# A change to a kernel

A Trainium2 kernel in raw Bass. Each change is traced through the code before it is run; then its result is given, and at the end why.

## The inputs

From the reference program:

~~~python
kernel_name = 'mk_flamingo_gated_d2_seqx_r4_aa1a4b'
~~~

The reference program's inputs, by name, type and shape:

~~~text
x: float32 [8, 112, 256]
ctx_1024: float32 [8, 375, 256]
mask_Bx1xSxS2_ik1: int32 [8, 1, 112, 375]
mask_BxSxS2_bk1: bool [8, 112, 375]
g_xattn: float32 [2]
g_ffn: float32 [2]
L0_xattn_Wq: float32 [256, 256]
L0_xattn_bq: float32 [256]
L0_xattn_Wk: float32 [256, 256]
L0_xattn_bk: float32 [256]
L0_xattn_Wv: float32 [256, 256]
L0_xattn_bv: float32 [256]
L0_xattn_Wo: float32 [256, 256]
L0_ffn_Ws1: float32 [256, 1024]
L0_ffn_bs1: float32 [1024]
L0_ffn_Ws2: float32 [512, 256]
L0_ffn_bs2: float32 [256]
L0_ffn_We1: float32 [12, 256, 1536]
L0_ffn_be1: float32 [12, 1536]
L0_ffn_We2: float32 [12, 768, 256]
L0_ffn_be2: float32 [12, 256]
L0_ffn_Wr: float32 [256, 12]
L0_ffn_br: float32 [12]
L1_xattn_Wq: float32 [256, 256]
L1_xattn_Wk: float32 [256, 256]
L1_xattn_Wv: float32 [256, 256]
L1_xattn_Wo: float32 [256, 256]
L1_ffn_Wp: float32 [256, 256]
L1_ffn_bp: float32 [256]
L1_ffn_We: float32 [8, 256, 256]
L1_ffn_be: float32 [8, 256]
L1_ffn_Vg: float32 [8, 256, 64]
~~~

## The kernel

This version passes the check below. Parts that the changes do not touch are left out, as marked.

~~~python
from contextlib import ExitStack
import concourse.bass as bass
from concourse import mybir
F32 = mybir.dt.float32
F32R = mybir.dt.float32r
BF16 = mybir.dt.bfloat16
I32 = mybir.dt.int32
U32 = mybir.dt.uint32
U8 = mybir.dt.uint8
ALU = mybir.AluOpType
ACT = mybir.ActivationFunctionType
AX = mybir.AxisListType
B = 8
S = 112
D = 256
# ... lines 16 to 21 left out
DH = D // H
# ... lines 23 to 29 left out
E0 = 12
HR = 768
HM = HR // 128
HS = 512
SM = HS // 128
TAU = 1.5
SLOT = 200
PIECE = SLOT // 2
ET = 2 * B * S // SLOT + E0
TB = 5
XROWS = ET + 2
ZR = 4
TURN, YTURN = 6, 4
THR = -(-B * S // SLOT)
E1 = 8
R1 = 64
EP = E1 // 2
# ... lines 47 to 57 left out
def constants():
# ... lines 59 to 70 left out
    c[:, C_THR:C_THR + THR] = (np.arange(THR) + 1) * SLOT
# ... lines 72 to 76 left out
def above(eng, sem, value):
    if not isinstance(value, int) or value > 0:
        eng.wait_ge(sem, value)
def hold(eng, sem, value, passed):
    if not isinstance(value, int) or value > 0:
        eng.wait_ge(sem, value)
        eng.sem_inc(passed, 1)
def pairs(eng, body, n=B // 2):
    for u in range(2):
        body(u, u)
    with eng.Fori(1, n - 1) as i:
# ... lines 88 to 93 left out
def at(ap, b):
    return ap[:, b:b + 1] if isinstance(b, int) else ap[:, bass.ds(b, 1)]
# ... lines 96 to 100 left out
class Memory:
# ... lines 102 to 104 left out
    def open_phase(self, nc):
        self.spent, self.live = self.live, (ExitStack(), [])
        stack, handles = self.live
        def sem(name):
            handles.append(stack.enter_context(nc.semaphore(name)))
            return handles[-1]
# ... lines 111 to 118 left out
def build(nc, d, phases=6):
    with ExitStack() as ctx:
        def sb(name, shape, dt=F32, stack=ctx):
            return stack.enter_context(nc.sbuf_tensor(name, shape, dt))
# ... lines 123 to 141 left out
        m.bank = [ctx.enter_context(nc.psum_tensor(f"bank{i}", [128, 512], F32)) for i in range(8)]
        m.passed = ctx.enter_context(nc.semaphore("passed"))
        m.ctx_in = [ctx.enter_context(nc.semaphore(f"ctx{u}_in")) for u in range(2)]
        m.kv_done, m.kv_copied = ctx.enter_context(nc.semaphore("kv_done")), ctx.enter_context(nc.semaphore("kv_copied"))
        m.kh_done, m.kl_done, m.v_zero = (ctx.enter_context(nc.semaphore(n)) for n in ("ctx_kh_done", "ctx_kl_done", "ctx_v_zero"))
        m.keys_out = [ctx.enter_context(nc.semaphore(f"keys{u}_out")) for u in range(2)]
        m.rows_in, m.turned, m.turned_copied = (ctx.enter_context(nc.semaphore(n)) for n in ("slots_in", "slots_turned", "slots_copied"))
        m.contexts_in = ctx.enter_context(nc.semaphore("contexts_in"))
        spent = [ap[:].rearrange("p k n -> p (k n)") for ap in (m.ws1, m.ws2)]
        m.early = [f[:, i * KD * KEYS:(i + 1) * KD * KEYS].rearrange("p (k n) -> p k n", k=KD) for f, i in ((spent[0], 0), (spent[0], 1), (spent[1], 0))]
        m.wo_in = ctx.enter_context(nc.semaphore("wo_in"))
        m.later_in = ctx.enter_context(nc.semaphore("later_in"))
# ... lines 154 to 160 stand in the diff
        silu_attention_phase(nc, d, m)
        if phases > 1:
            with ExitStack() as kv:
                m.ks = sb("ks1", [128, 2, H // 2, EVEN], F32R, kv)
                m.v = sb("v", [KW, B, KT * H // 2, 3, DH], F32, kv)
# ... lines 166 to 168 left out
                m.first_tile = sb("first_tile", [1, E0 + 2], I32, kv)
                m.first_tiles = sb("first_tiles", [1, E0 // 2], I32, kv)
                m.xg_d = nc.dram_tensor("xg", [((1 << TB) + 3) * SLOT, D], F32, kind="Internal").ap()
                m.keys_d = nc.dram_tensor("keys", [B, 2, D, KEYS], F32, kind="Internal").ap()
                m.queries_d = nc.dram_tensor("queries", [2, D, B * S], F32, kind="Internal").ap()
                m.y_d = nc.dram_tensor("y", [((1 << TB) + 1) * SLOT, D], F32, kind="Internal").ap()
# ... lines 175 to 181 stand in the diff
                soft_attention_phase(nc, d, m)
        if phases > 4:
            gated_phase(nc, d, m)
        else:
            with nc.semaphore("x_out") as x_out, nc.Block() as block:
# ... lines 187 to 192 left out
def load_expert_first(eng, d, m, e, u):
    w1_in = m.expert_in[0]
    src = d["L0_ffn_We1"][e:e + 1] if isinstance(e, int) else d["L0_ffn_We1"][bass.ds(e, 1)]
    eng.dma_start(m.w1[:, u, :, :], src.rearrange("a (k p) n -> p (a k) n", p=128)).then_inc(w1_in[u], 16)
def load_expert_rest(eng, d, m, e, u):
    def of(ap):
        return ap[e:e + 1] if isinstance(e, int) else ap[bass.ds(e, 1)]
    b1_in, w2_in = m.expert_in[1:]
    eng.dma_start(m.b1[:, u, :], of(d["be12T"]).rearrange("a p n -> (a p) n")).then_inc(b1_in[u], 16)
    eng.dma_start(m.w2[:, u, :, :], of(d["L0_ffn_We2"]).rearrange("a (k p) n -> p (a k) n", p=128)).then_inc(w2_in[u], 16)
def load_context(sp, d, m, b, u):
# ... lines 204 to 213 stand in the diff
            for t in ((0, 1) if part == 0 else (2,)):
                for k in range(KD):
                    mm = pe.matmul(bank[:KW, (t % 2) * D:(t % 2 + 1) * D], m.ctxT[:, u, k, t * KW:(t + 1) * KW],
                                   m.wv1[:, k, :], start=k == 0, stop=k == KD - 1)
        else:
            above(pe, m.kl_done, 2 * (b - 1) + part - 1)
            for k in range(KD):
                mm = pe.matmul(bank[:, 0:KEYS], m.wk1[:, k, (part - 2) * 128:(part - 1) * 128], m.ctxT[:, u, k, :],
                               start=k == 0, stop=k == KD - 1)
        mm.then_inc(m.kv_done, 1)
def project_halves(pe, m, b, banks, ch, cl, wk, wv, c_split):
    u = b % 2
    pe.wait_ge(c_split, b - 2)
    for part in range(4):
        bank = banks[part]
        if part < 2:
            pe.wait_ge(m.kv_copied, 2 * (b - 1) + part + 1)
            for t in ((0, 1) if part == 0 else (2,)):
# ... lines 232 to 237 left out
        else:
            pe.wait_ge(m.kl_done, 2 * (b - 1) + part - 1)
            n = 0
            for w, c in ((wk[0], ch), (wk[0], cl), (wk[1], ch)):
                for k in range(KD):
                    mm = pe.matmul(bank[:, 0:EVEN], w[:, k, (part - 2) * 128:(part - 1) * 128], c[u][:, k, :],
# ... lines 244 to 246 left out
def copy_context(act, m, b, banks):
# ... lines 248 to 250 left out
    for part in range(2):
        ts = slice(0, 2) if part == 0 else slice(2, 3)
        n = (ts.stop - ts.start) * D
        act.wait_ge(m.kv_done, 4 * b + part + 1)
        dst = m.v[:, b, ts.start * H // 2:ts.stop * H // 2, 0::2, :]
        act.activation(dst, banks[part][:KW, 0:n].rearrange("p (i a r) -> p i a r", a=2, r=DH), ACT.Copy).then_inc(m.kv_copied, 1)
    above(act, m.keys_out[u], 8 * (b - u))
    for k in range(KD):
        act.wait_ge(m.kv_done, 4 * b + 3 + k)
        act.activation(m.khl[:, u, 0, k, :], banks[2 + k][:, 0:KEYS], ACT.Copy).then_inc(m.kh_done, 1)
def low_context(dve, m, b, banks):
    u = b % 2
    for k in range(KD):
        dve.wait_ge(m.kh_done, KD * b + k + 1)
        dve.tensor_tensor(m.khl[:, u, 1, k, :], banks[2 + k][:, 0:KEYS], m.khl[:, u, 0, k, :].bitcast(F32),
# ... lines 266 to 288 left out
def transpose_rows(pe, m, banks, rows_done, turned, turned_copied):
    ring = len(banks)
    for t in range(B):
        pe.wait_ge(rows_done, t + 1)
        above(pe, turned_copied, t - ring + 1)
        for k in range(KD):
            mm = pe.transpose(banks[t % ring][:, k * S:(k + 1) * S], m.xn[:, t, k * 128:(k + 1) * 128], m.ident[:S, :S])
        mm.then_inc(turned, 1)
def copy_turned(act, m, banks, turned, turned_copied):
    for t in range(B):
        act.wait_ge(turned, t + 1)
        act.activation(m.xT[:, :, t * S:(t + 1) * S], banks[t % len(banks)][:, 0:KD * S].rearrange("p (k n) -> p k n", k=KD),
                       ACT.Copy).then_inc(turned_copied, 1)
def silu_attention_phase(nc, d, m):
    sem = m.open_phase(nc)
    with ExitStack() as ctx:
        def sb(name, shape, dt=F32):
            return ctx.enter_context(nc.sbuf_tensor(name, shape, dt))
# ... lines 307 to 330 left out
        q_done, qh_copied, ql_copied, qdh_done, qdl_done = (sem(n) for n in ("q_done", "qh_copied", "ql_copied", "qdh_done", "qdl_done"))
# ... lines 332 to 340 left out
        with nc.Block() as block:
            @block.sync
            def _(sp):
                sp.dma_start(wk[:], d["L0_xattn_WkT"].rearrange("(k p) n -> p k n", p=128)).then_inc(wk_in, 16)
                def context(b, u):
                    hold(sp, v_done, 2 * (b - 1), m.passed)
                    cs = d["ctxT"][b:b + 1] if isinstance(b, int) else d["ctxT"][bass.ds(b, 1)]
                    sp.dma_start(ctxT[:, u, :, :], cs.rearrange("a (k p) n -> p (a k) n", p=128)).then_inc(ctx_in[u], 16)
                    hold(sp, keep_done, b - 1, m.passed)
                    ms = d["mask0"][b:b + 1] if isinstance(b, int) else d["mask0"][bass.ds(b, 1)]
                    sp.dma_start(maskr[:, u, :, :], ms.rearrange("a (t p) q -> p (a t) q", p=KW)).then_inc(mask_in[u], 16)
                def stack_low(b, u):
                    hold(sp, kl_done, KD * (b + 1), m.passed)
# ... lines 354 to 367 left out
            def _(pool):
# ... lines 369 to 372 left out
                pool.wait_ge(ql_copied, NQ)
# ... lines 374 to 391 left out
            def _(act):
# ... lines 393 to 407 left out
                def high_keys(b, u):
                    for k in range(KD):
                        act.wait_ge(k_done, KD * b + k + 1)
                        for a in range(2):
                            rows = slice(64 * a, 64 * a + 64)
                            ins = act.activation(ks[rows, u, 2 * k + a, :], m.bank[3 + k][rows, 0:KEYS], ACT.Identity, bias=bk[rows, k:k + 1])
                        ins.then_inc(kh_done, 1)
                def spread_high(b, u):
                    above(act, score_done, C * (b - 1))
                    q = q2[:, 0, :, b * S:(b + 1) * S] if isinstance(b, int) else q2[:, 0, :, bass.ds(b * S, S)]
# ... lines 418 to 420 left out
                def spread_low(b, u, js):
                    if js[0] == 0:
                        hold(act, score_done, C * (b - 1), m.passed)
                    q = q2[:, 1, :, b * S:(b + 1) * S] if isinstance(b, int) else q2[:, 1, :, bass.ds(b * S, S)]
# ... lines 425 to 430 left out
                for n in range(2 * NQ):
                    act.wait_ge(q_done, n + 1)
                    act.activation(q2[:, 0, n % NQ, (n // NQ) * 4 * S:(n // NQ + 1) * 4 * S], m.bank[n % 3][:, 0:4 * S],
                                   ACT.Identity, bias=bq[:, n % NQ:n % NQ + 1]).then_inc(qh_copied, 1)
                    if n == NQ - 1:
                        act.wait_ge(qh_copied, NQ)
                        spread_high(0, 0)
                def silu_batch(b, u):
                    for c in range(C):
# ... lines 440 to 443 left out
                        if c == KT - 1 and not known(b, B - 1):
                            if known(b, 0):
                                act.wait_ge(ql_copied, 2 * NQ)
# ... lines 447 to 453 left out
            def _(dve):
# ... lines 455 to 471 left out
                def low_keys(b, u):
                    for k in range(KD):
                        dve.wait_ge(kh_done, KD * b + k + 1)
                        for a in range(2):
                            rows = slice(64 * a, 64 * a + 64)
# ... lines 477 to 482 left out
                for n in range(2 * NQ):
                    if n == NQ:
                        copy_values(0, 0)
                    dve.wait_ge(qh_copied, n + 1)
                    half = slice((n // NQ) * 4 * S, (n // NQ + 1) * 4 * S)
                    dve.scalar_tensor_tensor(out=q2[:, 1, n % NQ, half], in0=m.bank[n % 3][:, 0:4 * S], scalar=bq[:, n % NQ:n % NQ + 1],
                                             in1=q2[:, 0, n % NQ, half].bitcast(F32), op0=ALU.add, op1=ALU.subtract).then_inc(ql_copied, 1)
# ... lines 490 to 515 left out
            def _(pe):
# ... lines 517 to 538 left out
                for n in range(2 * NQ):
# ... lines 540 to 545 left out
                    above(pe, ql_copied, n - 2)
# ... lines 547 to 550 left out
                    mm.then_inc(q_done, 1)
                pe.wait_ge(m.wo_in, 16)
                def scores(b, u, g):
# ... lines 554 to 557 left out
                    for t in range(KT):
                        c = g * KT + t
                        if known(b, 0) and c < 3:
                            pe.wait_ge(ql_copied, (7, 8, 8)[c])
                        above(pe, silu_done, C * b + c - 2)
                        for part in range(2):
                            mm = pe.matmul(m.bank[c % 3][:KW, 0:4 * S], ks[:, u, g, t * KW:(t + 1) * KW],
                                           qd[:, u, part, g, :, :], start=part == 0, stop=part == 1)
# ... lines 566 to 604 left out
def route_phase(nc, d, m):
    sem = m.open_phase(nc)
    wr, br, ws1, bs1, ws2, bs2, ys, wts, pos, xg_d = m.wr, m.br, m.ws1, m.bs1, m.ws2, m.bs2, m.ys, m.wts, m.pos, m.xg_d
    with ExitStack() as ctx:
        def sb(name, shape, dt=F32):
            return ctx.enter_context(nc.sbuf_tensor(name, shape, dt))
        zeros = sb("zeros", [PIECE, ZR * D])
# ... lines 612 to 617 left out
        gap, ex, den = sb("gap", [S, B]), sb("ex", [S, B]), sb("den", [S, B])
# ... lines 619 to 623 left out
        over, tiles = sb("over", [128, E0, THR]), sb("tiles", [128, E0])
        low, start, end = sb("low", [128, E0, E0]), sb("start", [128, E0]), sb("end", [128, E0])
        base, picked, posf = sb("base", [S, B, E0]), sb("picked", [S, 2, B, E0]), sb("posf", [S, 2, B])
        zero_done, zero_out, scattered = sem("rzero_done"), sem("rzero_out"), sem("scattered")
        row_stat, row_mv, row_dev, row_rstd, rows_done, turned, turned_copied = (sem("r" + n) for n in
# ... lines 629 to 635 stand in the diff
        with nc.Block() as block:
            @block.sync
            def _(sp):
                load_expert_first(sp, d, m, 0, 0)
                load_expert_rest(sp, d, m, 0, 0)
                sp.wait_ge(zero_done, 1)
                xz = xg_d[SLOT:(XROWS + 1) * SLOT, :].rearrange("(c p r) n -> c p (r n)", p=PIECE, r=ZR)
                for c in range(2 * XROWS // ZR):
                    sp.dma_start(xz[c], zeros[:]).then_inc(zero_out, 16)
                load_expert_first(sp, d, m, 1, 1)
                load_expert_rest(sp, d, m, 1, 1)
                for b in range(2):
# ... lines 648 to 665 stand in the diff
                for t in range(B):
                    for c in range(2):
                        pool.indirect_dma_start(out=xg_d, out_offset=bass.IndirectOffsetOnAxis(ap=pos[:, c, t:t + 1], axis=0),
                                                in_=m.xn[:, t, :], in_offset=None).then_inc(scattered, 16)
                pool.wait_ge(scattered, 16 * 2 * B)
            @block.scalar
            def _(act):
# ... lines 673 to 677 left out
                act.activation(ex[:], gap[:], ACT.Exp).then_inc(ex_done, 1)
# ... lines 679 to 685 left out
            def _(dve):
                count = [0]
                def then(ins):
                    ins.then_inc(step, 1)
                    count[0] += 1
                    dve.wait_ge(step, count[0])
# ... lines 692 to 698 left out
                dve.memset(run[:, 0, :], float(SLOT)).then_inc(both_done, 1)
# ... lines 700 to 719 left out
                then(dve.tensor_scalar(den[:], ex[:], 1.0, None, ALU.add))
                then(dve.reciprocal(wts[:, 0, :], den[:]))
                then(dve.tensor_tensor(wts[:, 1, :], ex[:], wts[:, 0, :], ALU.mult))
# ... lines 723 to 733 left out
                then(dve.tensor_tensor(end[:], start[:], tiles[:], ALU.add))
                then(dve.tensor_tensor(base[:], m.bank[7][:S, 128:128 + B * E0].rearrange("p (t e) -> p t e", t=B),
                                       run[:S, 0:B, :], ALU.add))
                then(dve.scalar_tensor_tensor(out=base[:], in0=spread_over(start[:S, :], 1, B), scalar=float(SLOT), in1=base[:],
                                              op0=ALU.mult, op1=ALU.add))
                then(dve.tensor_tensor(picked[:], hot[:], spread_over(base[:], 1, 2), ALU.mult))
                then(dve.tensor_reduce(posf[:], picked[:], AX.X, ALU.add))
                dve.tensor_copy(pos[:], posf[:]).then_inc(pos_done, 1)
                hidden_rows(1)
# ... lines 743 to 749 stand in the diff
                for n in range(2, 2 * SM):
                    hidden_rows(n)
                for t in range(B):
                    dve.wait_ge(y_done, t + 1)
                    dve.tensor_tensor(ys[:, t, :], m.bank[t % 2][:S, 0:D], bs2[:], ALU.add).then_inc(y_copied, 1)
            @block.tensor
            def _(pe):
                def second_values():
                    pe.wait_ge(m.ctx_in[1], 16)
                    for part in range(2):
                        if part == 1:
                            pe.wait_ge(m.kv_copied, 1)
                        for t in ((0, 1) if part == 0 else (2,)):
                            for k in range(KD):
                                mm = pe.matmul(banks1[part][:KW, (t % 2) * D:(t % 2 + 1) * D], m.ctxT[:, 1, k, t * KW:(t + 1) * KW],
# ... lines 765 to 773 left out
                project_context(pe, m, 0, m.bank[2:6])
# ... lines 775 to 783 left out
                def hidden(n):
                    above(pe, act_done, n - 1)
                    half, part = n // SM, n % SM
                    for a in range(2):
                        for k in range(KD):
                            mm = pe.matmul(m.bank[2 + 2 * (n % 2) + a][:, 0:4 * S],
                                           ws1[:, k, (a * SM + part) * 128:(a * SM + part + 1) * 128],
# ... lines 791 to 812 left out
def load_slots(eng, m, j):
    rows = m.xg_d[(j + 1) * SLOT:(j + 2) * SLOT, :] if isinstance(j, int) else m.xg_d[bass.ds(j * SLOT + SLOT, SLOT), :]
    eng.dma_start(m.xg[:], rows.rearrange("(a p) n -> p a n", p=PIECE)).then_inc(m.rows_in, 16)
def turn_slots(pe, m, j):
    pe.wait_ge(m.rows_in, 16 * j + 16)
    above(pe, m.turned_copied, j)
    for k in range(KD):
        for a in range(2):
            mm = pe.transpose(m.bank[TURN][:, k * SLOT + a * PIECE:k * SLOT + (a + 1) * PIECE], m.xg[:, a, k * 128:(k + 1) * 128],
                              m.ident[:PIECE, :PIECE])
    mm.then_inc(m.turned, 1)
def copy_turned_slots(act, m, j):
    act.wait_ge(m.turned, j + 1)
    act.activation(m.xgT[:], m.bank[TURN][:, 0:KD * SLOT].rearrange("p (k n) -> p k n", k=KD), ACT.Copy).then_inc(m.turned_copied, 1)
    load_slots(act, m, j + 1)
def expert_phase(nc, d, m):
    sem = m.open_phase(nc)
    with ExitStack() as ctx:
        def sb(name, shape, dt=F32):
# ... lines 832 to 837 stand in the diff
        yT_copied, y_turned = sem("eyT_copied"), sem("ey_turned")
        w1_in, b1_in, w2_in = m.expert_in
        m.y_out = y_out
        def experts(eng, expert, tile, after=None):
            def pair(i, more):
                three = eng.value_load(m.first_tiles[0:1, bass.ds(i, 1)], min_val=0, max_val=(1 << 3 * TB) - 1)
                bounds = [three & (1 << TB) - 1, (three >> TB) & (1 << TB) - 1, three >> 2 * TB]
                for u in range(2):
                    expert(i, u)
                    with eng.Fori(bounds[u], bounds[u + 1]) as j:
# ... lines 848 to 850 left out
            with eng.Fori(0, E0 // 2 - 1) as i:
                pair(i, True)
            pair(E0 // 2 - 1, False)
        with nc.Block() as block:
            @block.sync
            def _(sp):
                sp.sem_inc(y_out, 16)
# ... lines 858 to 861 left out
                def store(j, u):
                    hold(sp, y_copied, j + 1, m.passed)
                    sp.dma_start(m.y_d[bass.ds(j * SLOT, SLOT), :].rearrange("(a p) n -> p a n", p=PIECE), y[:]).then_inc(y_out, 16)
                def rest(i, u, end):
                    hold(sp, yT_copied, end + 1, m.passed)
                    load_expert_rest(sp, d, m, 2 * i + u + 2, u)
# ... lines 868 to 879 stand in the diff
                for t in range(B):
                    pool.wait_ge(m.shared_added, t + 1)
                    pool.tensor_tensor(m.x[:, t, :], m.ys[:, t, :], m.x[:, t, :], ALU.add).then_inc(m.shared_added, 1)
                for b in range(2):
                    pool.wait_ge(m.keys_out[b], 16)
                    for c in range(4):
                        pool.wait_ge(m.turned_copied, 4 * b + c + 2)
# ... lines 887 to 892 stand in the diff
                    for c in range(C):
                        act.wait_ge(g_done, C * j + c + 1)
                        act.wait_ge(act_done, C * j + c + 1)
                        for i in range(2):
                            ins = act.activation(gel[:, c, i, :], m.bank[2 * c + 1][:, i * SLOT:(i + 1) * SLOT], ACT.Gelu,
# ... lines 898 to 900 left out
                experts(act, lambda i, u: hold(act, b1_in[u], 16 * i + 16, m.passed), gelus,
                        lambda i, u, end: load_expert_first(act, d, m, 2 * i + u + 2, u))
                end = act.value_load(m.first_tile[0:1, E0:E0 + 1], min_val=1, max_val=ET)
                hold(act, m.rows_in, 16 * end + 32, m.passed)
            @block.vector
            def _(dve):
                dve.sem_inc(act_done, C)
                def rows(j):
                    dve.wait_ge(y_turned, j + 1)
                    dve.wait_ge(y_out, 16 * j + 16)
                    dve.tensor_copy(y[:], m.bank[YTURN][:PIECE, 0:2 * D].rearrange("p (a n) -> p a n", a=2)).then_inc(y_copied, 1)
                def multiply(j, u):
                    rows(j)
                    for c in range(C):
# ... lines 915 to 917 left out
                        for i in range(2):
                            ins = dve.scalar_tensor_tensor(out=act_e[:, 2 * c + i, :], in0=m.bank[2 * c][:, i * SLOT:(i + 1) * SLOT],
# ... lines 920 to 923 left out
                    dve.tensor_tensor(yT[:], m.bank[7][:, 0:KD * SLOT].rearrange("p (k n) -> p k n", k=KD),
                                      spread_over(m.b1[:, u, 2 * HM:2 * HM + KD], 2, SLOT), ALU.add).then_inc(yT_copied, 1)
                def biases(i, u):
                    hold(dve, b1_in[u], 16 * i + 16, m.passed)
                experts(dve, biases, multiply)
                rows(dve.value_load(m.first_tile[0:1, E0:E0 + 1], min_val=1, max_val=ET))
            @block.tensor
            def _(pe):
                pe.sem_inc(y_done, 1)
                def turn_back(j):
                    pe.wait_ge(yT_copied, j + 1)
                    for o in range(KD):
                        for a in range(2):
                            mm = pe.transpose(m.bank[YTURN][:PIECE, a * D + o * 128:a * D + (o + 1) * 128], yT[:, o, a * PIECE:(a + 1) * PIECE],
                                              m.ident)
                    mm.then_inc(y_turned, 1)
                def tile(j, u):
                    pe.wait_ge(m.turned_copied, j + 1)
                    for c in range(C):
# ... lines 943 to 945 left out
                        for a, done in ((1, g_done), (0, h_done)):
                            for i in range(2):
                                part = a * HM + 2 * c + i
                                for k in range(KD):
                                    mm = pe.matmul(m.bank[2 * c + a][:, i * SLOT:(i + 1) * SLOT], m.w1[:, u, k, part * 128:(part + 1) * 128],
# ... lines 951 to 955 left out
                    for k in range(HM):
                        if k % 2 == 0:
                            pe.wait_ge(act_done, C * (j + 1) + k // 2 + 1)
                        for o in range(KD):
                            mm = pe.matmul(m.bank[7][:, o * SLOT:(o + 1) * SLOT], m.w2[:, u, k, o * 128:(o + 1) * 128], act_e[:, k, :],
                                           start=k == 0 and o == 0, stop=k == HM - 1 and o == KD - 1)
                    mm.then_inc(y_done, 1)
                def weights(i, u):
                    pe.wait_ge(w1_in[u], 16 * i + 16)
# ... lines 965 to 970 stand in the diff
    with ExitStack() as ctx:
        def sb(name, shape, dt=F32):
            return ctx.enter_context(nc.sbuf_tensor(name, shape, dt))
        ks = m.ks
        qs = sb("qs1", [128, 2, KD, B * S], F32R)
# ... lines 976 to 985 left out
        least = sb("least", [S, PR])
        rsum, rinv = sb("hsum", [S, 2, H]), sb("hinv", [S, 2, H])
        rT = m.xe_last[:H, 0:2 * S].rearrange("p (u n) -> p u n", u=2)
        got = [sem(f"got{t}") for t in range(B)]
        added = sem("added")
        row_stat, row_mv, row_dev, row_rstd, rows_done, turned, turned_copied = (sem(n + "1") for n in
            ("row_stat", "row_mv", "row_dev", "row_rstd", "rows_done", "turned", "turned_copied"))
        q_done, qh_copied, ql_copied, queries_out = (sem(n + "1") for n in ("q_done", "qh_copied", "ql_copied", "queries_out"))
        qd_zero = sem("qd_zero1")
        ks_in, qd_in = [sem("ks1_in0"), sem("ks1_in1")], [sem("qd1_in0"), sem("qd1_in1")]
        mask_in = [sem("mask1_in0"), sem("mask1_in1")]
        bias_done, score_done, max_done, exp_done = (sem(n + "1") for n in
            ("bias_done", "score_done", "max_done", "exp_done"))
        pT_done, pT_copied, pTa_copied, pv_done = sem("pT_done1"), sem("pT_copied1"), sem("pTa_copied1"), sem("pv_done1")
        rinv_done, rT_done, rT_copied, rb_done, norm_done = (sem(n + "1") for n in
# ... lines 1001 to 1012 left out
        first = [flat[1][:, q * 4 * S:(q + 1) * 4 * S] for q in range(EP)]
        second = [flat[0][:, KD * E1 * R1:KD * E1 * R1 + 4 * S], m.xe_last[:]] + [
            ap[:].rearrange("p k n -> p (k n)")[:, 0:4 * S] for ap in (m.wk1, m.wv1)]
        m.xe = [first, second]
# ... lines 1017 to 1024 left out
        HB = B // 2
# ... lines 1026 to 1028 left out
        ch, cl = ([qs[:, a, :, u * 4 * S:u * 4 * S + EVEN] for u in range(2)] for a in range(2))
# ... lines 1030 to 1032 left out
        def wait_probs_copied(eng, b, h):
            if h < 0:
                b, h = b - 1, h + H
            if isinstance(b, int) and b < 0:
                return
            if h in AH:
                eng.wait_ge(pTa_copied, len(AH) * b + AH.index(h) + 1)
            else:
# ... lines 1041 to 1047 stand in the diff
                    first = 32 * c + DH * a
                    eng.dma_start(qd[first:first + DH, u, a::2, :].bitcast(F32), rows[a]).then_inc(landed, 16)
        with nc.Block() as block:
            @block.sync
            def _(sp):
                def read_keys(b):
                    u = b % 2
                    sp.wait_ge(m.keys_out[u], 8 * (b - u) + 16)
                    for c in range(4):
                        sp.dma_start(ks[32 * c:32 * c + 32, u, :, 0:KEYS].bitcast(F32),
                                     m.keys_d[b, c % 2].rearrange("(i r) n -> r i n", r=32)).then_inc(ks_in[u], 16)
                def read_mask(b):
# ... lines 1060 to 1068 stand in the diff
                sp.dma_start(m.ctxT[:, 1, :, :], d["ctxT"][7].rearrange("(k p) n -> p k n", p=128)).then_inc(m.ctx_in[1], 16)
                store_keys(sp, m, 2)
                sp.wait_ge(got[0], 32)
                for b in range(2):
# ... lines 1073 to 1084 stand in the diff
                    read_queries(sp, b, range(4), qd_in[b % 2])
                    read_mask(b)
                sp.wait_ge(m.kv_done, 4 * B)
                sp.dma_start(m.vg, d["VgT"].rearrange("(k p) n -> p k n", p=128)).then_inc(vg_in, 16)
                for q in range(EP - 1):
# ... lines 1090 to 1092 left out
            def _(pool):
                for u in range(2):
                    for part in (ch, cl):
                        pool.memset(part[u][:, :, KEYS:EVEN].bitcast(F32), 0.0).then_inc(even_zero, 1)
                end = pool.value_load(m.first_tile[0:1, E0:E0 + 1], min_val=1, max_val=ET)
                hold(pool, m.y_out, 16 * end + 32, m.passed)
                for t in range(B):
                    for c in range(2):
                        pool.indirect_dma_start(out=yg[:, c, t, :], out_offset=None, in_=m.y_d[0:(ET + 2) * SLOT, :],
                                                in_offset=bass.IndirectOffsetOnAxis(ap=m.pos[:, c, t:t + 1], axis=0)).then_inc(got[t], 16)
# ... lines 1103 to 1115 left out
                pool.wait_ge(ql_copied, 2 * KD)
# ... lines 1117 to 1124 left out
            def _(act):
                def half_rows_deviations(half):
                    act.wait_ge(row_mv, HB * (half + 1))
                    ts = slice(HB * half, HB * (half + 1))
                    act.activation(m.dev[:, ts], m.mv[:, ts, 1], ACT.Sqrt, bias=m.const[:S, C_EPS:C_EPS + 1]).then_inc(row_dev, 1)
                def half_turned(half):
                    for t in range(HB * half, HB * (half + 1)):
# ... lines 1132 to 1134 left out
                def high_queries(half):
                    for k in range(KD):
                        act.wait_ge(q_done, KD * half + k + 1)
                        act.activation(qs[:, 0, k, half * 4 * S:(half + 1) * 4 * S], qbank[k][:, 0:4 * S], ACT.Copy).then_inc(qh_copied, 1)
# ... lines 1139 to 1193 left out
                def half_deviations(half):
                    act.wait_ge(mv2, HB * (half + 1))
                    ts = slice(HB * half, HB * (half + 1))
                    act.activation(m.dev[:, ts], m.mv[:, ts, 1], ACT.Sqrt, bias=m.const[:S, C_EPS:C_EPS + 1]).then_inc(dev2, 1)
                half_deviations(0)
                for half in range(2):
                    for t in range(HB * half, HB * (half + 1)):
# ... lines 1201 to 1210 left out
            def _(dve):
# ... lines 1212 to 1220 left out
                def normalise_half(half):
                    dve.wait_ge(row_dev, half + 1)
                    ts = slice(HB * half, HB * (half + 1))
                    dve.reciprocal(m.rstd[:, ts], m.dev[:, ts]).then_inc(row_rstd, 1)
                    dve.wait_ge(row_rstd, half + 1)
                    for t in range(HB * half, HB * (half + 1)):
                        dve.tensor_scalar(m.xn[:, t, :], m.x[:, t, :], m.mv[:, t, 0:1], m.rstd[:, t:t + 1],
                                          ALU.subtract, ALU.mult).then_inc(rows_done, 1)
                def low_queries(half):
                    for k in range(KD):
                        dve.wait_ge(qh_copied, KD * half + k + 1)
                        cols = slice(half * 4 * S, (half + 1) * 4 * S)
                        dve.tensor_tensor(qs[:, 1, k, cols], qbank[k][:, 0:4 * S], qs[:, 0, k, cols].bitcast(F32),
                                          ALU.subtract).then_inc(ql_copied, 1)
# ... lines 1235 to 1252 left out
                add_rows(3)
                low_context(dve, m, 5, m.bank[2:6])
                low_halves(7)
                normalise_half(0)
                add_rows(4)
                low_context(dve, m, 6, m.bank[2:6])
                add_rows(5)
                add_rows(6)
                add_rows(7)
                low_queries(0)
                normalise_half(1)
                low_context(dve, m, 7, m.bank[2:6])
                low_queries(1)
                def maximum(b, u, h):
                    n = H * b + h
                    above(dve, exp_done, n - PR + 1)
                    dve.wait_ge(score_done, n + 1)
                    dve.tensor_tensor_reduce(sm[:, n % PR, :], m.bank[n % 3][:S, 0:KEYS], bias[:, u, :], -SCALE, FAR,
# ... lines 1271 to 1315 left out
                def half_stats(half):
                    dve.wait_ge(x_done, B if half else HB)
                    for t in range(HB * half, HB * (half + 1)):
                        dve.bn_stats(m.stat[:, t, :], m.x[:, t, :]).then_inc(stat2, 1)
                    for t in range(HB * half, HB * (half + 1)):
                        dve.wait_ge(stat2, t + 1)
                        dve.bn_aggr(m.mv[:, t, :], m.stat[:, t, :]).then_inc(mv2, 1)
                def half_rows(half):
                    dve.wait_ge(dev2, half + 1)
                    ts = slice(HB * half, HB * (half + 1))
                    dve.reciprocal(m.rstd[:, ts], m.dev[:, ts]).then_inc(rstd2, 1)
                    dve.wait_ge(rstd2, half + 1)
                    for t in range(HB * half, HB * (half + 1)):
                        dve.tensor_scalar(m.xn[:, t, :], m.x[:, t, :], m.mv[:, t, 0:1], m.rstd[:, t:t + 1],
                                          ALU.subtract, ALU.mult).then_inc(rows2, 1)
                def low_rows(half):
                    for t in range(HB * half, HB * (half + 1)):
                        dve.wait_ge(turned2_copied, t + 1)
                        cols = slice(t * S, (t + 1) * S)
                        dve.tensor_tensor(m.xTl[:, :, cols], m.bank[t % 2][:, 0:KD * S].rearrange("p (k n) -> p k n", k=KD),
                                          m.xTh[:, :, cols].bitcast(F32), ALU.subtract).then_inc(turned2_low, 1)
                def make_gram():
                    dve.wait_ge(gram_zero, 1)
                    dve.wait_ge(g_done, 2)
                    for a in range(2):
                        rows = slice(64 * a, 64 * a + 64)
# ... lines 1342 to 1356 left out
            def _(pe):
                def turn_rows(half):
                    for t in range(HB * half, HB * (half + 1)):
# ... lines 1360 to 1364 left out
                def project_queries(half):
                    pe.wait_ge(turned_copied, HB * (half + 1))
                    above(pe, ql_copied, KD * half)
                    for c in range(KD):
                        for k in range(KD):
# ... lines 1370 to 1376 stand in the diff
                    project_halves(pe, m, b, m.bank[2:6], ch, cl, wks, wvs, c_split)
                turn_rows(0)
                project_queries(0)
                project_halves(pe, m, 7, m.bank[2:6], ch, cl, wks, wvs, c_split)
                turn_rows(1)
                project_queries(1)
                pe.wait_ge(ql_copied, 2 * KD)
# ... lines 1384 to 1435 left out
                def batch(b, u):
                    first = known(b, 0)
                    for h in range(H):
                        scores(b, u, h)
                        if h >= TL or not first:
                            turn_probs(b if h >= TL else b - 1, (h - TL) % H)
                        if h in (1, 5) and not first:
# ... lines 1443 to 1445 left out
                        if not first:
# ... lines 1447 to 1461 left out
                def products(first):
                    for q in range(first, first + 2):
# ... lines 1464 to 1471 left out
                for half in range(2):
                    for t in range(HB * half, HB * (half + 1)):
# ... lines 1474 to 1480 left out
                        if t == HB + 1:
# ... lines 1482 to 1487 left out
                    pe.wait_ge(turned2_low, HB * (half + 1))
# ... lines 1489 to 1502 left out
    half, q = n // EP, n % EP
# ... lines 1504 to 1507 left out
    half, q = n // EP, n % EP
    dve.wait_ge(m.u_done, n + 1)
    dve.tensor_tensor(m.xe[half][q], m.bank[4 + n % 4][:, 0:4 * S], m.xe[half][q], ALU.mult).then_inc(m.z_done, 1)
def gated_phase(nc, d, m):
    sem = m.open_phase(nc)
    with ExitStack() as ctx:
        def sb(name, shape, dt=F32):
            return ctx.enter_context(nc.sbuf_tensor(name, shape, dt))
# ... lines 1516 to 1526 left out
        gap, ex, rw = sb("gap1", [S, B, E1]), sb("ex1", [S, B, E1]), sb("rw", [S, B, E1])
# ... lines 1528 to 1530 left out
        cnt, none = sb("cnt", [S, 1]), sb("none", [S, 1])
# ... lines 1532 to 1536 left out
        wp_in, we_in = sem("wp_in"), sem("we_in")
# ... lines 1538 to 1544 left out
        step, res_done, r2_done = sem("gate_step"), sem("res_done"), sem("r2_done")
        hot_done, both2_done, rwt_done, x_based = (sem(n) for n in ("hot_done", "both2_done", "rwt_done", "x_based"))
        out_done = [sem("out_done0"), sem("out_done1")]
        def part(q):
            return slice(q * (E1 * D // EP), (q + 1) * (E1 * D // EP))
# ... lines 1550 to 1552 left out
        with nc.Block() as block:
            @block.sync
            def _(sp):
                sp.dma_start(we_last[:], d["WeT"].rearrange("(k p) n -> p k n", p=128)[:, :, part(EP - 1)]).then_inc(we_in, 16)
                sp.dma_start(wp[:], d["WpT"].rearrange("(k p) n -> p k n", p=128)).then_inc(wp_in, 16)
                sp.wait_ge(bb_zero, 1)
                for first in (0, EB, 32, 32 + EB):
                    sp.dma_start(bb[first:first + E1, :], d["L1_ffn_be"]).then_inc(bb_in, 16)
                    sp.dma_start(bb[first + E1:first + EB, :], d["L1_ffn_bp"].partition_broadcast(1)).then_inc(bb_in, 16)
# ... lines 1562 to 1567 left out
            def _(pool):
# ... lines 1569 to 1576 left out
                for q in range(EP):
                    for k in range(KD):
                        pool.wait_ge(weh_done, KD * q + k + 1)
                        pool.tensor_tensor(wel[:, k, part(q)], we[q][:, k, :], weh[:, k, part(q)].bitcast(F32), ALU.subtract).then_inc(low_done, 1)
# ... lines 1581 to 1599 left out
            def _(act):
# ... lines 1601 to 1603 left out
                def high_expert(q):
                    for k in range(KD):
                        act.activation(weh[:, k, part(q)], we[q][:, k, :], ACT.Copy).then_inc(weh_done, 1)
                def norms(half):
                    for t in range(4 * half, 4 * half + 4):
                        act.activation(junk[:, t, :], m.xn[:, t, :], ACT.Square, accum_out=norm2[:, t:t + 1]).then_inc(norm_done, 1)
                high_expert(0)
# ... lines 1611 to 1624 stand in the diff
                    act.wait_ge(wT_done, half + 1)
                    act.activation(w64T[:, 4 * half:4 * half + 4, :], m.bank[0][:64, 0:4 * S].rearrange("p (t n) -> p t n", t=4),
                                   ACT.Copy).then_inc(wT_copied, 1)
                for t in range(B):
                    act.wait_ge(base_done, t // 2 * 2 + 2)
                    act.activation(based[:, t, :], base(t), ACT.Copy, scale=m.gates[:S, 3:4]).then_inc(base_copied, 1)
            @block.vector
            def _(dve):
                count = [0]
                def then(ins):
                    ins.then_inc(step, 1)
                    count[0] += 1
                    dve.wait_ge(step, count[0])
# ... lines 1638 to 1641 left out
                for half in range(2):
                    ts = slice(4 * half, 4 * half + 4)
# ... lines 1644 to 1654 left out
                then(dve.tensor_reduce(rsum[:], ex[:], AX.X, ALU.add))
                then(dve.reciprocal(rinv[:], rsum[:]))
                then(dve.tensor_tensor(rw[:], ex[:], spread_over(rinv[:], 2, E1), ALU.mult))
# ... lines 1658 to 1671 left out
                then(dve.tensor_scalar(none[:], cnt[:], 0.0, None, ALU.is_equal))
                dve.wait_ge(hot_done, 2)
                then(dve.scalar_tensor_tensor(out=mask[:], in0=hot[:, 0, :, :], scalar=none[:, 0:1], in1=over[:],
# ... lines 1675 to 1705 left out
            def _(pe):
# ... lines 1707 to 1725 left out
                def experts(i):
# ... lines 1727 to 1731 left out
                    for xs, ws in ((xTh, weh), (xTh, wel), (xTl, weh)):
                        for k in range(KD):
                            mm = pe.matmul(ebank[i % 5][:S, :], xs[:, k, t * S:(t + 1) * S], ws[:, k, part(q)],
# ... lines 1735 to 1819 left out
~~~

## The check

Each version is built for the chip and then run in the instruction-level simulator with its race detector on. The run must end, and the outputs must be finite and agree with the reference within bounds. A version can fail by a data race, a semaphore race, a deadlock, NaN or inf, wrong values, a read of memory that it has not written, or a refusal by the build. The simulator fills memory that was never written with NaN and refuses most reads of bytes that still belong to an earlier tile.

## Change 1, to the kernel above

~~~diff
--- before.py
+++ after.py
@@ -154,7 +154,6 @@
         m.pad_zero, m.ks_first, m.qd_first = (ctx.enter_context(nc.semaphore(n)) for n in ("ks_pad_zero", "ks_first", "qd1_first"))
         m.u_done, m.z_done = ctx.enter_context(nc.semaphore("gram_done")), ctx.enter_context(nc.semaphore("gram_summed"))
         m.early_in = ctx.enter_context(nc.semaphore("we_early_in"))
-        m.none_out = ctx.enter_context(nc.semaphore("none_out"))
         m.shared_added = ctx.enter_context(nc.semaphore("shared_added"))
         m.expert_in = [[ctx.enter_context(nc.semaphore(f"{n}{u}_in")) for u in range(2)] for n in ("w1_", "b1_", "w2_")]
         m.ident = m.const[:, C_ID:C_ID + 128]
@@ -175,7 +174,6 @@
                 with ExitStack() as ex:
                     m.w1, m.w2 = sb("w1", [128, 2, KD, 2 * HR], F32, ex), sb("w2", [128, 2, HM, D], F32, ex)
                     m.b1 = sb("b1", [128, 2, 2 * HM + KD], F32, ex)
-                    m.none = sb("no_rows", [PIECE, 2 * D], F32, ex)
                     m.xg, m.xgT = sb("xg_rows", [PIECE, 2, D], F32, ex), sb("xgT", [128, KD, SLOT], F32, ex)
                     route_phase(nc, d, m)
                     expert_phase(nc, d, m)
@@ -204,10 +202,10 @@
     hold(sp, m.kv_done, 4 * (b - 1), m.passed)
     src = d["ctxT"][b:b + 1] if isinstance(b, int) else d["ctxT"][bass.ds(b, 1)]
     sp.dma_start(m.ctxT[:, u, :, :], src.rearrange("a (k p) n -> p (a k) n", p=128)).then_inc(m.ctx_in[u], 16)
-def project_context(pe, m, b, banks):
+def project_context(pe, m, b, banks, parts=range(4)):
     u = b % 2
     pe.wait_ge(m.ctx_in[u], 8 * (b - u) + 16)
-    for part in range(4):
+    for part in parts:
         bank = banks[part]
         if part < 2:
             above(pe, m.kv_copied, 2 * (b - 1) + part + 1)
@@ -629,7 +627,7 @@
             ("row_stat", "row_mv", "row_dev", "row_rstd", "rows_done", "turned", "turned_copied"))
         logit_done, gap_done, ex_done, both_done, count_done, pos_done = (sem(n) for n in
             ("logit_done", "gap_done", "ex_done", "both_done", "count_done", "pos_done"))
-        step, tiles_done, none_done = sem("route_step"), sem("tiles_done"), sem("none_done")
+        step = sem("route_step")
         h_done, gelu_done, act_done, y_done, y_copied = (sem(n) for n in
             ("sh_done", "sgelu_done", "sact_done", "sy_done", "sy_copied"))
         banks1 = [m.bank[i] for i in (6, 2, 4, 5)]
@@ -648,18 +646,11 @@
                     store_keys(sp, m, b)
                 sp.wait_ge(scattered, 16 * 2 * B)
                 load_slots(sp, m, 0)
-                sp.wait_ge(none_done, 1)
-                sp.wait_ge(tiles_done, 1)
-                end = sp.value_load(m.first_tile[0:1, E0:E0 + 1], min_val=1, max_val=ET)
-                with sp.Fori(end, ET + 1) as j:
-                    sp.dma_start(m.y_d[bass.ds(j * SLOT + SLOT, SLOT), :].rearrange("(p a) n -> p (a n)", p=PIECE),
-                                 m.none[:]).then_inc(m.none_out, 16)
             @block.gpsimd
             def _(pool):
                 m.clear_spent(pool)
                 pool.memset(m.v[:, :, :, 1, :], 0.0).then_inc(m.v_zero, 1)
                 pool.memset(m.ks[:, :, :, KEYS:EVEN].bitcast(F32), 0.0).then_inc(m.pad_zero, 1)
-                pool.memset(m.none[:], 0.0).then_inc(none_done, 1)
                 pool.memset(zeros[:], 0.0).then_inc(zero_done, 1)
                 pool.wait_ge(zero_out, 16 * (2 * XROWS // ZR))
                 pool.wait_ge(pos_done, 1)
@@ -743,7 +734,6 @@
                 then(dve.tensor_copy(m.first_tile[:, 0:E0], start[0:1, :]))
                 then(dve.tensor_copy(m.first_tile[:, E0:E0 + 1], end[0:1, E0 - 1:E0]))
                 then(dve.tensor_scalar(m.first_tile[:, E0 + 1:E0 + 2], end[0:1, E0 - 1:E0], -1.0, float(ET + 1), ALU.mult, ALU.add))
-                dve.sem_inc(tiles_done, 1)
                 then(dve.scalar_tensor_tensor(out=three[:], in0=start[0:1, 1::2], scalar=float(1 << TB), in1=start[0:1, 0::2], op0=ALU.mult, op1=ALU.add))
                 then(dve.scalar_tensor_tensor(out=three[:], in0=end[0:1, 1::2], scalar=float(1 << 2 * TB), in1=three[:], op0=ALU.mult, op1=ALU.add))
                 then(dve.tensor_copy(m.first_tiles[:], three[:]))
@@ -832,6 +822,8 @@
             return ctx.enter_context(nc.sbuf_tensor(name, shape, dt))
         C = HM // 2
         gel, act_e = sb("gel_e", [128, C, 2, SLOT]), sb("act_e", [128, HM, SLOT])
+        none = sb("no_rows", [PIECE, 2 * D])
+        none_done, none_out = sem("none_done"), sem("none_out")
         yT, y = sb("y_turned", [128, KD, SLOT]), sb("y_rows", [PIECE, 2, D])
         g_done, h_done, gelu_done, act_done, y_done, y_copied, y_out = (sem("e" + n) for n in
             ("g_done", "h_done", "gelu_done", "act_done", "y_done", "y_copied", "y_out"))
@@ -868,12 +860,11 @@
                 experts(sp, lambda i, u: None, store, rest)
                 end = sp.value_load(m.first_tile[0:1, E0:E0 + 1], min_val=1, max_val=ET)
                 store(end, 0)
-                spare = sp.value_load(m.first_tile[0:1, E0 + 1:E0 + 2], min_val=1, max_val=ET + 1)
-                hold(sp, m.none_out, 16 * spare, m.passed)
             @block.gpsimd
             def _(pool):
                 m.clear_spent(pool)
                 pool.memset(yT[:], 0.0).then_inc(yT_copied, 1)
+                pool.memset(none[:], 0.0).then_inc(none_done, 1)
                 for t in range(B):
                     pool.tensor_scalar(m.ys[:, t, :], m.ys[:, t, :], m.gates[:S, 2:3], None, ALU.mult).then_inc(m.shared_added, 1)
                 pool.tensor_scalar(m.wts[:], m.wts[:], m.gates[:S, 2:3], None, ALU.mult).then_inc(m.shared_added, 1)
@@ -887,6 +878,12 @@
                         pool.dma_start(m.ks[32 * c:32 * c + 32, b, :, 0:KEYS].bitcast(F32),
                                        m.keys_d[b, c % 2].rearrange("(i r) n -> r i n", r=32)).then_inc(m.ks_first, 16)
                 pool.wait_ge(m.ks_first, 128)
+                pool.wait_ge(none_done, 1)
+                end = pool.value_load(m.first_tile[0:1, E0:E0 + 1], min_val=1, max_val=ET)
+                with pool.Fori(end, ET + 1) as j:
+                    pool.dma_start(m.y_d[bass.ds(j * SLOT + SLOT, SLOT), :].rearrange("(p a) n -> p (a n)", p=PIECE), none[:]).then_inc(none_out, 16)
+                spare = pool.value_load(m.first_tile[0:1, E0 + 1:E0 + 2], min_val=1, max_val=ET + 1)
+                pool.wait_ge(none_out, 16 * spare)
             @block.scalar
             def _(act):
                 def gelus(j, u):
@@ -965,6 +962,7 @@
                     hold(pe, w2_in[u], 16 * i + 16, m.passed)
                 experts(pe, weights, tile)
                 turn_back(pe.value_load(m.first_tile[0:1, E0:E0 + 1], min_val=1, max_val=ET))
+                project_context(pe, m, 2, m.bank[2:6], range(2))
     m.close_phase()
 def soft_attention_phase(nc, d, m):
     sem = m.open_phase(nc)
@@ -1041,7 +1039,7 @@
                 eng.wait_ge(pT_copied, (H - len(AH)) * b + len([i for i in range(h + 1) if i not in AH]))
         def read_queries(eng, b, parts, landed):
             u = b % 2
-            eng.wait_ge(queries_out, 16 * (b // HB + 1))
+            eng.wait_ge(queries_out, 16 * min(b // 2 + 1, 3))
             for c in parts:
                 rows = m.queries_d[c // 2, :, b * S:(b + 1) * S].rearrange("(i a r) n -> a r i n", a=2, r=DH)
                 for a in range(2):
@@ -1060,9 +1058,9 @@
                     u = b % 2
                     above(sp, bias_done, b - 1)
                     sp.dma_start(maskr[:, u, :], d["mask1"][b]).then_inc(mask_in[u], 16)
-                def store_queries(half):
+                def store_queries(half, first, end):
                     sp.wait_ge(ql_copied, KD * (half + 1))
-                    cols = slice(half * 4 * S, (half + 1) * 4 * S)
+                    cols = slice(first * S, end * S)
                     sp.dma_start(m.queries_d.rearrange("a (k p) n -> p (a k) n", p=128)[:, :, cols],
                                  qs[:].rearrange("p a k n -> p (a k) n")[:, :, cols].bitcast(F32)).then_inc(queries_out, 16)
                 sp.wait_ge(c_split, 1)
@@ -1073,12 +1071,13 @@
                     read_mask(b)
                 for b in range(3, 7):
                     store_keys(sp, m, b)
-                store_queries(0)
+                store_queries(0, 0, 2)
                 sp.wait_ge(qd_zero, 1)
                 read_queries(sp, 0, (0, 1), qd_in[0])
+                store_queries(0, 2, 4)
                 read_queries(sp, 1, range(4), qd_in[1])
                 store_keys(sp, m, 7)
-                store_queries(1)
+                store_queries(1, 4, 8)
                 for b in range(2, B):
                     sp.wait_ge(score_done, H * (b - 1))
                     read_keys(b)
@@ -1370,7 +1369,7 @@
                             mm = pe.matmul(qbank[c][:, 0:4 * S], m.wq1[:, k, c * 128:(c + 1) * 128],
                                            m.xT[:, k, half * 4 * S:(half + 1) * 4 * S], start=k == 0, stop=k == KD - 1)
                         mm.then_inc(q_done, 1)
-                project_context(pe, m, 2, m.bank[2:6])
+                project_context(pe, m, 2, m.bank[2:6], range(2, 4))
                 pe.wait_ge(w_split, 2)
                 pe.wait_ge(even_zero, 4)
                 for b in range(3, 7):
@@ -1611,14 +1610,14 @@
                 norms(0)
                 high_expert(1)
                 copy_sums(0)
+                high_expert(2)
                 norms(1)
                 copy_sums(1)
-                high_expert(2)
+                act.wait_ge(we_in, 16)
+                high_expert(3)
                 act.wait_ge(r2_done, 1)
                 act.activation(res[:], r2[:], ACT.Sqrt).then_inc(res_done, 1)
                 act.activation(warm[:], norm2[:, 0:1], ACT.Exp, scale=0.0)
-                act.wait_ge(we_in, 16)
-                high_expert(3)
                 act.wait_ge(gap_done, 1)
                 act.activation(ex[:], gap[:], ACT.Exp, scale=-1.0).then_inc(ex_done, 1)
                 for half in range(2):
~~~

### Trace

1. Hunks in order.
   - `m.none_out` and the outer `m.none` (`no_rows`, [100, 512] F32) go.
   - `project_context` gains `parts`.
   - Route loses `tiles_done` and `none_done`, the SP loop of zero stores to `y_d`, the Pool memset and a DVE `sem_inc`.
   - Expert gains `none`, `none_done`, `none_out`. SP loses the spare wait. Pool gains the memset, the store loop and the final wait.
   - PE in expert gains parts 0 and 1 of context 2, in banks 2 and 3, incrementing `kv_done`. Soft keeps parts 2 and 3.
   - `read_queries` now waits on `queries_out` for `16 * min(b // 2 + 1, 3)`. `store_queries` takes column bounds and is called three times: (0,2), (2,4), (4,8).
   - Gated ACT reorders `high_expert(2)` and `high_expert(3)`.

2. Zero rows: who writes `none`? `pool.memset(none[:], 0.0)` raises `none_done` to 1, and `pool.wait_ge(none_done, 1)` precedes the DMAs. ET = 2·8·112//200 + 12 = 8 + 12 = 20. The loop runs j = end..20 and writes slots end+1..21. For end = 1 that is slots 2..21, 20 stores, and `spare` = 21 − 1 = 20, so the wait is for 320. For end = 20 it is one store into slot 21 and a wait for 16. The wait asks for every increment, so completion order inside the loop does not matter.

3. Do these stores touch the expert stores? SP's `store(j, u)` writes slot j for j = 0..end−1, and then `store(end, 0)` writes slot end. Slots 0..end and end+1..21 are disjoint. The soft gather reads slots 0..21 (`(ET + 2) * SLOT` rows) after the expert block, whose Pool stream ends with the full wait. `first_tile` is produced in the route phase, and its only reader there, SP's `value_load`, goes with `tiles_done`, so removing `tiles_done` leaves no reader in that phase unguarded. Every printed use of the removed names went too. `none` takes 2 KiB per partition in expert as before and nothing in route, so space does not grow. Pool issuing a DMA between SBUF and DRAM is legal.

4. Early projection: b = 2, u = 0, and `ctx_in[0]` must reach 8·2 + 16 = 32. The load of context 2 lies in left-out lines. Soft's printed SP start shows no such load before the old projection, and nothing printed puts it later than this point. The wait protects the data wherever the load is issued. `kv_copied` must reach 3 for part 0 and 4 for part 1. Contexts 0 and 1 give 2 value copies each, and route's `store_keys` for both contexts depends on the key copies, which ACT issues after the value copies in `copy_context`. The exact call for context 1 is left out.

5. Are banks 2 and 3 free? In expert, C = 3 and the `m.bank[2 * c + a]` banks are 0..5. Bank 2 holds h for c = 1, read by DVE; bank 3 holds g for c = 1, read by ACT for the Gelu. On the last tile the y matmuls wait for `act_done` up to C·(j+1) + 3, so DVE has finished c = 0..2, and each of those products uses the Gelu result. Then `turn_back` waits for `yT_copied`. The remaining readers are on `YTURN` = 4 and `TURN` = 6. No bank collision follows. `kv_done` rises to 9 and 10, the same values that `copy_context` waits for at b = 2 in soft, and parts 2 and 3 then give 11 and 12. That suspicion closes on `4 * b + part + 1`.

6. Queries, the first trips. `store_queries(0, 0, 2)` is DMA Q1, adding 16. `read_queries(sp, 0, (0, 1), ...)` waits for 16·min(1,3) = 16, so Q1 has landed before SP goes on. `store_queries(0, 2, 4)` is Q2. `read_queries(sp, 1, ...)` waits for b // 2 + 1 = 1, hence 16, already true. It reads columns S..2S, written by Q1. That is right as data, but nothing here observes Q2.

7. Next on SP: `store_keys(sp, m, 7)` concerns the keys, and `store_queries(1, 4, 8)` waits for `ql_copied` ≥ 2·(1+1) = 4, a DVE count. It then issues Q3 on the same `queries_out`. Does anything between Q2 and Q3 wait for 32? In the printed SP code, no. So Q2 and Q3 can be in flight together, each adding up to 16 above the base of 16.

8. First later trip, b = 2: SP waits `score_done` ≥ 8, which says that batch 0's scores are done and nothing about Q2. Then `read_queries(sp, 2, ...)` waits for min(2,3)·16 = 32 and reads columns 2S..3S, written by Q2. The count 32 is 16 from Q1 plus any 16 out of the 32 that Q2 and Q3 supply. The Trainium skill's page "DMA: Bandwidth & Descriptors" says that completion is not FIFO per issuing engine and that two DMAs in flight on one semaphore can satisfy a wait before the first has fully landed. Being on the same queue does not close this.

9. Was this so before? Old Q1 was observed at 16 by the b = 0 read before the old second store was issued, and b ≥ 4 asked for 32, the full total. The intermediate value was therefore unambiguous. Now b = 4..7 ask for 48, the full total and safe. Only b = 2 and b = 3 ask for 32, and at b = 2 the two producers are unordered. Score progress for batch 0 gives no chain from Q2 either.

10. Gated ACT: `high_expert` still runs q = 0, 1, 2, 3, so `weh_done` keeps its meaning of KD·q + k + 1 for Pool. `act.wait_ge(we_in, 16)` still precedes q = 3, whose source is `we_last`. `high_expert(2)` moves ahead of `norms(1)` with no write in common with it. Sqrt and the warming Exp stay after `r2_done`. This reorder holds.

11. Weighing: the zero-row move and the early projection close on counts and banks. The query split leaves a wait for 32 that either the (2,4) store or the (4,8) store can meet, and this shape is fixed in program order on SP, so a detector working on ordering should meet it on every schedule. The dependent DRAM read is unprotected for the same reason, but the root is the shared count. The forecast is a semaphore race on `queries_out`.

Verdict before the run: it fails with a semaphore race (chance of passing: 14 in 100).

### Result

The version failed with a semaphore race.

~~~text
SemaphoreRace: SP (I-3754) waits for semaphore $222 queries_out1 >= 32, which can be met by SP (I-3733) (incremented it to 32) and also by SP (I-3746) (incremented it to 48): on hardware the wait may pass after either.
~~~

## Trying a fix

Steps 7 and 8 found it: I-3733 is the `(0, 2, 4)` store reaching 32, I-3746 the `(1, 4, 8)` store reaching 48, and I-3754 the batch-2 wait for 32. A wait for 32 between the stores must order them; it keeps the split.

~~~diff
--- before.py
+++ after.py
@@ -1078,4 +1078,5 @@
                 read_queries(sp, 1, range(4), qd_in[1])
                 store_keys(sp, m, 7)
+                sp.wait_ge(queries_out, 32)
                 store_queries(1, 4, 8)
                 for b in range(2, B):
~~~

At the new wait only the first two stores have been issued, so 32 needs both. The third increment is then ordered after those that batches 2 and 3 count, and their columns have landed. The second store needs nothing from later SP code, so no deadlock over the count follows. Space and totals stay. The remaining risk is a fault that the stop hid in the later soft or gated phases, whose lines are partly left out. Chance of passing: 87 in 100.

The patched version passed the check.

The pass confirms that the wait for 32 before `store_queries(1, 4, 8)` closes the race, and that no hidden fault shows under this check; the patched version was not run on a chip. The patch cures the fault and keeps the split. It gives up the overlap of the `(0, 2, 4)` and `(1, 4, 8)` stores. No run tested the change's other hunks alone.

## Why change 1 failed

An increment that a wait did not count is safe if it is ordered after that wait, or after the increments that the wait counted; here neither holds. The Trainium skill's page "DMA: Bandwidth & Descriptors" gives the reason: completion is not FIFO per issuing engine. Before the change, the read of batch 0 saw the first store's full count before the second and last store was issued, so each count had one meaning.

A chip could be harmed by the failing version: columns 2S to 3S of `queries_d` may be read before they land (not run). That page reports stale reads from this pattern in one trn2 test program.

The trace in hindsight. The forecast before the first run was right, and steps 7 and 8 decided it. Step 8 has one false number, "`score_done` ≥ 8". `first = 32 * c + DH * a` with a = 0, 1 and the key view `r=32` against `H // 2` give DH = 16 and H = 16, so `H * (b - 1)` is 16 for b = 2. Its conclusion, that batch 0's scores are done, stands. The load of context 2 and context 1's value copies in step 4 rested on left-out lines. The patched version keeps the zero-row move, the early projection and the ACT reorder, so the simulator settles those doubts for itself, not for the chip.

To carry over. When one DMA store is split into several on one semaphore, check for each intermediate wait value whether every store that it does not count is ordered after that wait, or after all the increments that it counts. If neither holds, a later completion may be able to meet that wait.
